# A change to a kernel

A Trainium2 kernel in raw Bass for eight cores. Each change is traced through the code before it is run; then its result is given, and at the end why.

## The inputs

From the reference program:

~~~python
kernel_name = 'mk_adaln_d1_jaxref_1024_5a232f'
~~~

The reference program's inputs, by name, type and shape, before any split over the cores:

~~~text
L0_attn_x: float32 [8, 4096, 1024]
L0_attn_norm1_w: float32 [1024]
L0_attn_norm1_b: float32 [1024]
L0_attn_wq: float32 [1024, 1024]
L0_attn_bq: float32 [1024]
L0_attn_wk: float32 [1024, 1024]
L0_attn_bk: float32 [1024]
L0_attn_wv: float32 [1024, 1024]
L0_attn_bv: float32 [1024]
L0_attn_wg: float32 [1024, 1024]
L0_attn_bg: float32 [1024]
L0_attn_wo: float32 [1024, 1024]
L0_attn_bo: float32 [1024]
L0_attn_gn_w: float32 [1024]
L0_attn_gn_b: float32 [1024]
L0_attn_norm2_w: float32 [1024]
L0_attn_norm2_b: float32 [1024]
L0_attn_w_in: float32 [1024, 5460]
L0_attn_b_in: float32 [5460]
L0_attn_w_out: float32 [2730, 1024]
L0_attn_b_out: float32 [1024]
L0_ffn_gamma1: float32 [1024]
L0_ffn_Wq: float32 [1024, 1024]
L0_ffn_bq: float32 [1024]
L0_ffn_Wdown: float32 [1024, 64]
L0_ffn_bdown: float32 [64]
L0_ffn_Wup: float32 [64, 2048]
L0_ffn_bup: float32 [2048]
L0_ffn_Wo: float32 [1024, 1024]
L0_ffn_bo: float32 [1024]
L0_ffn_gamma2: float32 [1024]
L0_ffn_Wg: float32 [1024, 8]
L0_ffn_bg: float32 [8]
L0_ffn_We: float32 [8, 1024, 1024]
L0_c: float32 [8, 1024]
L0_wmod: float32 [1024, 6144]
~~~

## The kernel

This version passes the check below. Parts that the changes do not touch are left out, as marked.

~~~python
import contextlib
import numpy as np
import concourse.bass as bass
import concourse.mybir as mybir
from concourse.bass_utils import run_bass_kernel_spmd
F32 = mybir.dt.float32
BF16 = mybir.dt.bfloat16
AF = mybir.ActivationFunctionType
ALU = mybir.AluOpType
AXL = mybir.AxisListType
D = 1024
NCH = 8
H = 16
HD = 64
T = 4096
TT = 256
NT = T // TT
CB = 128
NHID = 2730
NPD = 2816
NPC = 22
EPS1 = 1e-5
EPSR = 1e-6
INVD = 1.0 / D
def _gamma():
    return 1.0 - 2.0 ** (-5.0 - np.arange(H, dtype=np.float64))
def host_consts():
    gam = _gamma()
    n = np.arange(CB, dtype=np.float64)
    DT = np.zeros((128, H * 128), np.float32)
    for h in range(H):
        j, hh = h // 2, h % 2
        DT[:, (hh * 8 + j) * 128:(hh * 8 + j + 1) * 128] = np.tril(
            gam[h] ** (n[:, None] - n[None, :])).T.astype(np.float32)
    GCOLW = np.zeros((128, 1024), np.float32)
    for h in range(H):
        GCOLW[:, h * 64:(h + 1) * 64] = (
            gam[h] ** (127.0 - n)).astype(np.float32)[:, None]
    GROW = np.zeros((128, 8 * 128), np.float32)
    for j in range(8):
        GROW[0:64, j * 128:(j + 1) * 128] = (gam[2 * j] ** (n + 1)).astype(np.float32)[None, :]
        GROW[64:128, j * 128:(j + 1) * 128] = (gam[2 * j + 1] ** (n + 1)).astype(np.float32)[None, :]
    GBLK = np.zeros((128, 8), np.float32)
    for h in range(H):
        GBLK[64 * (h % 2):64 * (h % 2 + 1), h // 2] = np.float32(gam[h] ** 128)
    tok = np.arange(128) % 4
    qmask = np.where(tok[:, None] == tok[None, 0:64], 0.0, -1e30).astype(np.float32)
    return dict(DTc=DT, GROWc=GROW, GCOLWc=GCOLW, GBLKc=GBLK,
                identc=np.eye(128, dtype=np.float32), qmaskc=qmask)
def fmv(v):
    return np.ascontiguousarray(np.asarray(v, np.float32).reshape(-1, 128).T)
def permute_w_in(w_in, b_in):
    wu, wg = w_in[:, :NHID], w_in[:, NHID:]
    bu, bg = b_in[:NHID], b_in[NHID:]
    wp = np.zeros((D, 2 * NPD), np.float32)
    bp = np.zeros((1, 2 * NPD), np.float32)
    for j in range(NPC):
        lo, hi = j * 128, min((j + 1) * 128, NHID)
        wd = hi - lo
        if wd > 0:
            wp[:, 256 * j:256 * j + wd] = wu[:, lo:hi]
            wp[:, 256 * j + 128:256 * j + 128 + wd] = wg[:, lo:hi]
# ... lines 63 to 65 left out
class InTurn:
# ... lines 67 to 71 left out
    def go(self, ins, name):
        ins.then_inc(self.sems[name], 1)
        self.count[name] = self.count.get(name, 0) + 1
        self.name = name
    def settle(self):
        self.engine.wait_ge(self.sems[self.name], self.count[self.name])
    def __call__(self, ins, name):
        self.go(ins, name)
        self.settle()
def build(nc):
# ... lines 82 to 86 left out
    W_h = {k: din(k, [D, D]) for k in ("wq", "wk", "wv", "wg", "wo")}
# ... lines 88 to 90 left out
    fWdown_h = din("fWdown", [D, HD])
    fWup_h = din("fWup", [HD, 3 * D])
# ... lines 93 to 95 left out
    FMV = {"w1": NCH, "b1": NCH, "w2": NCH, "b2": NCH, "bq": NCH, "bk": NCH, "bg": NCH, "gnw": NCH,
           "gnb": NCH, "gamma1": NCH, "gamma2": NCH, "cuv": 2 * NPC, "f_bq": NCH, "f_bup": 3 * NCH}
    fmv_h = {k: din("fm_" + k, [128, n]) for k, n in FMV.items()}
    fbdown_h = din("fm_f_bdown", [HD, 1])
# ... lines 100 to 111 left out
    MODS = ("sa", "A", "ga", "sb", "B", "gb")
# ... lines 113 to 118 left out
    S = Semaphores()
# ... lines 120 to 124 left out
        S.part = name
# ... lines 126 to 128 left out
    def sb(name, shape, dt, stack):
        return stack.enter_context(nc.sbuf_tensor(name, list(shape), dt))
    NSUB = T // 128
    identb = sb("identb", [128, 128], BF16, big)
    fmt = {k: sb("v_" + k, [128, n], F32, big) for k, n in FMV.items()}
    fbdown = sb("v_fbdown", [HD, 1], F32, big)
# ... lines 135 to 140 left out
    pb = [big.enter_context(nc.psum_tensor(f"pb{i}", [128, 512], F32)) for i in range(8)]
    fm = lambda k: fmt[k]
    wst = contextlib.ExitStack()
    wsb = {k: sb("w_" + k, [128, NCH * D], BF16, wst) for k in W_h}
    DTc = sb("sb_DTc", [128, H * 128], BF16, wst)
    GROWc = sb("sb_GROWc", [128, 8 * 128], BF16, wst)
    GCOLW = sb("sb_GCOLW", [128, D], BF16, wst)
    GBLK = sb("GBLK", [128, 8], F32, wst)
    mods = {k: sb("mod_" + k, [128, D], F32, wst) for k in ("sa", "A")}
    st = contextlib.ExitStack()
    for k in ("ga", "sb", "B", "gb"):
        mods[k] = sb("mod_" + k, [128, D], F32, st)
# ... lines 153 to 167 left out
    def s_sync(e):
# ... lines 169 to 175 left out
        for k in FMV:
            e.dma_start(out=fm(k)[:], in_=fmv_h[k]).then_inc(S["small"], 16)
        e.dma_start(out=fbdown[:], in_=fbdown_h).then_inc(S["small"], 16)
        e.dma_start(out=GBLK[:], in_=cons_h["GBLKc"]).then_inc(S["small"], 16)
        for i, k in enumerate(MODS):
            if i >= 2:
# ... lines 182 to 184 left out
                e.dma_start(out=mod_s[i], in_=mods[k][:]).then_inc(S["modst"], 16)
        e.wait_ge(S["modst"], 16 * 4)
        e.wait_ge(S["small"], 16 * (2 + len(FMV)))
    def s_pool(e):
        for k in ("wq", "wk", "wv", "wg", "wo"):
            e.dma_start(out=wsb[k][:].rearrange("p (c n) -> p c n", n=D),
                        in_=W_h[k].rearrange("(c p) n -> p c n", p=128)).then_inc(S["w_ld"], 16)
        for dst, src in ((DTc, cons_h["DTc"]), (GROWc, cons_h["GROWc"]), (GCOLW, cons_h["GCOLWc"]),
                         (identb, cons_h["identc"])):
            e.dma_start(out=dst[:], in_=src).then_inc(S["w_ld"], 16)
        e.wait_ge(S["w_ld"], 16 * 9)
    def s_act(e):
        do = act_turn.on(e)
        e.wait_ge(S["cvec"], 16)
        do(e.activation(out=siluc[:], in_=c_sb[:], func=AF.Silu), "siluc")
        for s in range(3):
            strip_load(e, s, 4, 8, "stripA")
        for s in range(12):
            e.wait_ge(S["mod_mm"], s + 1)
            k = MODS[s // 2]
            do.go(e.activation(out=mods[k][:, 512 * (s % 2):512 * (s % 2 + 1)], in_=pb[s % 4][:],
                               func=AF.Identity,
                               bias=np.float32(1.0 if k in ("A", "B") else 0.0)), "modE")
            if s + 3 < 12:
                strip_load(e, s + 3, 4, 8, "stripA")
    def s_dve(e):
        do = dve_turn.on(e)
        e.wait_ge(S["siluc"], 1)
        do(e.tensor_copy(out=crep[:].rearrange("p (k m) -> p k m", m=128),
                         in_=siluc[:].unsqueeze(2).broadcast_to([128, 8, 128])), "crep")
        do(e.memset(onesel[:], 0.0), "va")
        for p in (0, 32, 64, 96):
            do(e.memset(onesel[p:p + 1, :], 1.0), "va")
        do(e.memset(browA[:], 0.0), "va")
        do(e.memset(browB[:], 0.0), "va")
        e.wait_ge(S["rowld"], 16 * 6)
        for k, f in (("bv", browf), ("bo", browf), ("b_out", browf2)):
            t, p = brows[k]
            hi, lo = slice(p, p + 1), slice(p + 32, p + 33)
            do(e.tensor_copy(out=t[hi, :], in_=f[hi, :]), "va")
            do(e.tensor_copy(out=brhi[lo, :], in_=f[lo, :]), "va")
            do(e.tensor_tensor(out=t[lo, :], in0=f[lo, :], in1=brhi[lo, :], op=ALU.subtract), "va")
        e.wait_ge(S["small"], 16 * (2 + len(FMV)))
        do(e.tensor_scalar_mul(out=fm("bq")[:], in0=fm("bq")[:], scalar1=0.125), "va")
        do(e.tensor_scalar_mul(out=fm("f_bq")[:], in0=fm("f_bq")[:], scalar1=0.125), "va")
        for i, k in ((2, "ga"), (5, "gb")):
            e.wait_ge(S["modE"], 2 * i + 2)
            m = mods[k][:]
            do(e.tensor_scalar(out=sgn[:], in0=m, scalar1=0.0, scalar2=2.0, op0=ALU.is_ge,
                               op1=ALU.mult), "va")
            do(e.scalar_tensor_tensor(out=m, in0=m, scalar=-1.0, in1=m, op0=ALU.mult, op1=ALU.max), "va")
            do(e.tensor_scalar_max(out=m, in0=m, scalar1=0.25), "va")
            do(e.scalar_tensor_tensor(out=m, in0=sgn[:], scalar=-1.0, in1=m, op0=ALU.add,
                                      op1=ALU.mult), "clamp")
# ... lines 239 to 242 left out
            e.wait_ge(S["stripA" + str(s % 3)], 16 * (s // 3 + 1))
            if s >= 4:
                e.wait_ge(S["modE"], s - 3)
            for k in range(NCH):
                mm = e.matmul(pb[s % 4][:], crep[:, 128 * k:128 * (k + 1)],
                              wstrips[s % 3][:, 512 * k:512 * (k + 1)],
                              start=(k == 0), stop=(k == NCH - 1))
            mm.then_inc(S["mod_mm"], 1)
    with nc.Block() as blk:
        blk.sync(s_sync)
        blk.gpsimd(s_pool)
        blk.vector(s_dve)
        blk.scalar(s_act)
        blk.tensor(s_pe)
    st.close()
    next_part("r")
    p1s = contextlib.ExitStack()
# ... lines 260 to 266 stand in the diff
    vt = [sb("r_vt%d" % i, [128, D], BF16, p1s) for i in range(3)]
    spt = sb("r_spt", [128, H * 128], BF16, p1s)
    Kd = sb("r_Kd", [128, D], BF16, p1s)
    Qt = sb("r_Qt", [128, D], BF16, p1s)
    G = sb("r_G", [128, 512], F32, p1s)
    Gbd = sb("r_Gbd", [128, D], BF16, p1s)
    sqb = sb("r_sqb", [128, D], F32, p1s)
# ... lines 274 to 281 stand in the diff
    SLOTS = range(-7, NSUB + 3)
    tiled = lambda s: (s // 2 + 1, s % 2)
    sub_ok = lambda n: 0 <= n < NSUB
    tile_ok = lambda tau: 0 <= tau < NT
    ring_of, ring_wo, places = [], [], 0
    for s in SLOTS:
        tau, k = tiled(s)
        if tile_ok(tau):
# ... lines 290 to 307 stand in the diff
            if sub_ok(n):
                e.wait_ge(S["xb"], 2 * n + 2)
                e.dma_start(out=xb_s[128 * n:128 * (n + 1), :], in_=hs[n % NH][:],
                            ).then_inc(S["xbst%d" % (n % NH)], 16)
        for i in range(NH):
            e.wait_ge(S["xbst%d" % i], 16 * (NSUB // NH))
    def p1_pe(e):
        ring = []
        def ring_bank(freed):
            g = len(ring)
            if g >= 2:
                e.wait_ge(S[ring[g - 2][0]], ring[g - 2][1])
            ring.append(freed)
            return pb[2 + g % 2]
        def scores(s, half):
            q, k = tv(qf[s // 2 % 2]), tv(kf[s // 2 % 2])
            t0 = 128 * (s % 2)
            e.wait_ge(S["pE"], 28 * (s // 2) + 16)
            if 4 * s + 2 * half:
                e.wait_ge(S["sp"], 4 * s + 2 * half)
            for jj in range(4):
                j = 4 * half + jj
                for hh in range(2):
                    mm = e.matmul(pb[hh][:, 128 * jj:128 * (jj + 1)],
                                  k[64 * hh:64 * (hh + 1), j, t0:t0 + 128],
                                  q[64 * hh:64 * (hh + 1), j, t0:t0 + 128],
                                  start=True, stop=True, tile_position=(64 * hh, 0))
# ... lines 335 to 359 stand in the diff
                                  start=(kc == 0), stop=(kc == NCH - 1))
                mm.then_inc(S["pj"], 1)
        def project_v(tau):
            xv = tv(xnT[tau % 2])
            for i in range(4):
                b, hf = i // 2, i % 2
                bank = ring_bank(("pE", 28 * tau + 16 + i + 1))
                for kc in range(NCH):
                    e.matmul(bank[:, 0:512], xv[:, kc, 128 * b:128 * (b + 1)],
                             wv_["wv"][:, kc, 512 * hf:512 * (hf + 1)], start=(kc == 0), stop=False)
# ... lines 370 to 378 stand in the diff
                tr = e.transpose(pb[4][:].bitcast(BF16)[:, 128 * j:128 * (j + 1)],
                                 tv(kf[s // 2 % 2])[:, j, 128 * (s % 2):128 * (s % 2 + 1)], identb[:])
            tr.then_inc(S["kT"], 1)
        def output(n):
            w = wf[:].rearrange("p (c t) -> p c t", t=128)
            e.wait_ge(S["gt"], n + 1)
            for hf in range(2):
                bank = ring_bank(("xb", 2 * n + hf + 1))
                for c in range(NCH):
                    e.matmul(bank[:, 0:512], w[:, c, :], wv_["wo"][:, c, 512 * hf:512 * (hf + 1)],
                             start=(c == 0), stop=False)
# ... lines 390 to 399 stand in the diff
            tr.then_inc(S["gT"], 1)
        def retention(s):
            v = vt[s % 3][:]
            e.wait_ge(S["sp"], 4 * s + 4)
# ... lines 404 to 410 stand in the diff
                e.matmul(bank[:, o:o + 128], Qt[:, 128 * j:128 * (j + 1)], Gbd[:, 128 * j:128 * (j + 1)],
                         start=True, stop=False)
                for hh in range(2):
                    mm = e.matmul(bank[:, o + 64 * hh:o + 64 * (hh + 1)],
                                  spt[:, 128 * (8 * hh + j):128 * (8 * hh + j + 1)],
                                  v[:, 128 * j + 64 * hh:128 * j + 64 * (hh + 1)],
                                  start=False, stop=(hh == 1))
# ... lines 418 to 423 stand in the diff
                    mm = e.matmul(pb[4][64 * hh:64 * (hh + 1), 64 * j:64 * (j + 1)], Kd[:, o:o + 64],
                                  v[:, o:o + 64], start=True, stop=True, tile_position=(0, 64 * hh))
            mm.then_inc(S["GU"], 1)
        e.wait_ge(S["zero"], 1)
        for s in SLOTS:
            tau, k = tiled(s)
            if sub_ok(s):
# ... lines 431 to 447 stand in the diff
                retention(s)
    def p1_act(e):
        do = act_turn.on(e)
        pe_group = {}
        def evict(out, n, func, **kw):
            g = pe_group["n"] = pe_group.get("n", 0) + 1
# ... lines 454 to 565 stand in the diff
                o = 128 * (8 * hh + 4 * half)
                e.wait_ge(S["St"], 4 * s + 2 * half + 2)
                do.go(e.tensor_tensor(out=spt[:, o:o + 512], in0=pb[hh][:], in1=DTc[:, o:o + 512],
                                      op=ALU.mult), "sp")
        for s in SLOTS:
            n = s - 1
            if sub_ok(n):
                if n:
                    e.wait_ge(S["Gb"], 2 * n)
                do(e.tensor_tensor(out=G[:].rearrange("p (j c) -> p j c", c=HD),
                                   in0=G[:].rearrange("p (j c) -> p j c", c=HD),
                                   in1=GBLK[:].unsqueeze(2).broadcast_to([128, 8, HD]), op=ALU.mult), "va")
                e.wait_ge(S["GU"], n + 1)
                do.go(e.tensor_tensor(out=G[:], in0=G[:], in1=pb[4][:], op=ALU.add), "G")
            if sub_ok(s):
# ... lines 581 to 594 stand in the diff
                for hf in range(2):
                    do.go(e.reduce_sum(out=gst[:, 8 * hf:8 * (hf + 1)],
                                       in_=pb[6 + hf][:].rearrange("p (h d) -> p h d", d=HD),
                                       axis=AXL.X), "gs")
                e.wait_ge(S["gq"], 2 * n + 2)
                do(e.reduce_sum(out=gst[:, 16:32], in_=sqb[:].rearrange("p (h d) -> p h d", d=HD),
                                axis=AXL.X), "va")
                do(e.tensor_scalar_mul(out=gst[:, 0:16], in0=gst[:, 0:16], scalar1=-1.0 / HD), "va")
# ... lines 603 to 619 stand in the diff
                    e.wait_ge(S["GU"], s)
# ... lines 621 to 626 stand in the diff
                    e.wait_ge(S["wo"], 2 * n + hf + 1)
# ... lines 628 to 663 stand in the diff
        blk.scalar(p1_act)
        blk.tensor(p1_pe)
    p1s.close()
    wst.close()
    next_part("f")
    p2s = contextlib.ExitStack()
    TT2 = 512
    NT2 = T // TT2
    winp_sb = sb("winp_sb", [128, NCH * 2 * NPD], BF16, p2s)
    wout_sb = sb("wout_sb", [128, NPC * D], BF16, p2s)
    garep = sb("garep", [128, D], F32, p2s)
    xb2 = [sb("xb2_%d" % i, [128, D], F32, p2s) for i in range(4)]
    nr2 = [sb("nr2_%d" % i, [128, D], BF16, p2s) for i in range(4)]
    xt2 = sb("xt2", [128, NCH * TT2], BF16, p2s)
    su2 = [sb("su2_%d" % i, [128, TT2], BF16, p2s) for i in range(2)]
    s_bf = sb("s_bf", [128, NPC * TT2], BF16, p2s)
# ... lines 680 to 689 left out
    def p2_sync(e):
# ... lines 691 to 709 left out
        for t in range(NT2):
# ... lines 711 to 713 left out
            for h in range(8 * t, 8 * t + 8):
                e.wait_ge(S["x1"], h + 1)
                e.dma_start(out=half(x1_s, h), in_=xo2[h % 3][:]).then_inc(S["x1st%d" % (h % 3)], 16)
                if h + 2 < 2 * NSUB:
                    load_residual(h + 2)
        for i in range(3):
            e.wait_ge(S["x1st%d" % i], 16 * len(range(i, 2 * NSUB, 3)))
# ... lines 721 to 727 left out
    def p2_pe(e):
        def norm_transposes(t, fills):
            for f in fills:
                if f == 0:
                    e.wait_ge(S["nrm"], 4 * (t + 1))
                if 4 * t + f >= 2:
                    e.wait_ge(S["xTE"], 2 * (4 * t + f - 1))
                for c in range(2):
                    for i in range(4):
                        tr = e.transpose(
                            pb[4 + f % 2][:].bitcast(BF16)[:, 512 * c + 128 * i:512 * c + 128 * (i + 1)],
                            nr2[i][:, 128 * (2 * f + c):128 * (2 * f + c + 1)], identb[:])
                tr.then_inc(S["xT"], 1)
        def output(t, i):
# ... lines 742 to 746 left out
            for hf in range(2):
# ... lines 748 to 753 left out
                e.matmul(bank[:, 0:512], sel_rows("b_out"), bias_rows("b_out", hf),
                         start=False, stop=True).then_inc(S["wo"], 1)
        norm_transposes(0, range(4))
        for t in range(NT2):
            e.wait_ge(S["xTE"], 8 * (t + 1))
# ... lines 759 to 770 left out
            if t + 1 < NT2:
                norm_transposes(t + 1, range(2))
            output(t, 0)
            if t + 1 < NT2:
                norm_transposes(t + 1, range(2, 4))
            for i in range(1, 4):
                output(t, i)
    def p2_act(e):
        do = act_turn.on(e)
        def rstd(t):
            e.wait_ge(S["bn"], 4 * (t + 1))
            if t:
                e.wait_ge(S["nrm"], 4 * t)
            do(e.activation(out=ln2[:], in_=mv2[:].rearrange("p (i k) -> p i k", k=2)[:, :, 1],
                            func=AF.Ln, bias=np.float32(EPS1)), "aa")
            do.go(e.activation(out=rs2[:], in_=ln2[:], func=AF.Exp, scale=np.float32(-0.5)), "rs")
        def norm_out(t):
            if t:
                e.wait_ge(S["uv"], 2 * NPC * t)
            for f in range(4):
                e.wait_ge(S["xT"], 4 * t + f + 1)
                for c in range(2):
                    ch = 2 * f + c
                    do.go(e.activation(out=xt2v[:, ch, :],
                                       in_=pb[4 + f % 2][:].bitcast(BF16)[:, 512 * c:512 * (c + 1)],
                                       func=AF.Identity, scale=fm("w2")[:, ch:ch + 1],
                                       bias=fm("b2")[:, ch:ch + 1]), "xTE")
        rstd(0)
        norm_out(0)
        for t in range(NT2):
            for j in range(NPC):
# ... lines 802 to 805 left out
                do.go(e.activation(out=su2[m % 2][:], in_=pb[2 * (j % 2)][:, 0:TT2], func=AF.Silu,
                                   bias=fm("cuv")[:, 2 * j:2 * j + 1]), "su")
# ... lines 808 to 811 left out
    def p2_dve(e):
        do = dve_turn.on(e)
        def stats(n):
            i = n % 4
            e.wait_ge(S["xb%d" % i], 16 * (n // 4 + 1))
            if n >= 4:
                e.wait_ge(S["rs"], n // 4)
            for hf in range(2):
                do(e.bn_stats(out=bst2[:, 6 * hf:6 * (hf + 1)],
                              in_=xb2[i][:, 512 * hf:512 * (hf + 1)]), "va")
            do(e.bn_aggr(out=mv2[:, 2 * i:2 * i + 2], in_=bst2[:]), "bn")
        def normalise(n):
            i = n % 4
            e.wait_ge(S["rs"], n // 4 + 1)
            if n >= 4:
                e.wait_ge(S["xT"], 4 * (n // 4))
            do.go(e.tensor_scalar(out=nr2[i][:], in0=xb2[i][:], scalar1=mv2[:, 2 * i:2 * i + 1],
                                  scalar2=rs2[:, i:i + 1], op0=ALU.subtract, op1=ALU.mult), "nrm")
        for i in range(4):
            stats(i)
        for i in range(4):
            normalise(i)
        for t in range(NT2):
            if t:
                e.wait_ge(S["wo"], 8 * t)
            for j in range(NPC):
# ... lines 838 to 840 left out
                do.go(e.scalar_tensor_tensor(out=sv3[:, j, :], in0=pb[2 * (j % 2) + 1][:, 0:TT2],
                                             scalar=fm("cuv")[:, 2 * j + 1:2 * j + 2],
                                             in1=su2[m % 2][:], op0=ALU.add, op1=ALU.mult), "sv")
                if t + 1 < NT2 and j in (2, 4, 6, 8):
                    stats(4 * (t + 1) + j // 2 - 1)
                if t + 1 < NT2 and j in (14, 16, 18, 20):
                    normalise(4 * (t + 1) + j // 2 - 7)
            for h in range(8 * t, 8 * t + 8):
                o, cols = xo2[h % 3][:], slice(512 * (h % 2), 512 * (h % 2 + 1))
# ... lines 850 to 852 left out
                e.wait_ge(S["wo"], h + 1)
                do(e.tensor_tensor(out=o, in0=pb[6 + h % 2][:, 0:512], in1=o, op=ALU.add), "ps")
                do(e.tensor_tensor(out=o, in0=o, in1=garep[:, cols], op=ALU.mult), "va")
                e.wait_ge(S["xr%d" % (h % 2)], 16 * (h // 2 + 1))
                do.go(e.tensor_tensor(out=o, in0=o, in1=xr2[h % 2][:], op=ALU.add), "x1")
# ... lines 858 to 869 left out
    fWd_sb = sb("fWd_sb", [128, NCH * HD], BF16, p3s)
    fWu_sb = sb("fWu_sb", [HD, 3 * D], BF16, p3s)
# ... lines 872 to 878 left out
    hrs = [sb("hr%d" % i, [128, D], BF16, p3s) for i in range(4)]
    hnT = [sb("hnT%d" % i, [128, NCH * TT], BF16, p3s) for i in range(2)]
    Qs = [sb("Qs%d" % i, [128, NCH * TT], BF16, p3s) for i in range(2)]
    Kc = [sb("Kc%d" % i, [128, 2 * NCH * TT], BF16, p3s) for i in range(2)]
    Vf = sb("Vf", [128, NCH * TT], BF16, p3s)
    VT = [sb("VT%d" % i, [128, NCH * TT], BF16, p3s) for i in range(2)]
    z_bf = sb("z_bf", [HD, TT], BF16, p3s)
# ... lines 886 to 890 left out
    bst = sb("bst", [128, 12], F32, p3s)
    mv = sb("mv", [128, 4 * 2], F32, p3s)
# ... lines 893 to 898 left out
    wdv = fWd_sb[:].rearrange("p (c n) -> p c n", n=HD)
# ... lines 900 to 902 left out
    SLOTS = range(-6, NSUB + 1)
    tiled = lambda s: (s // 2 + 1, s % 2)
    def p3_sync(e):
# ... lines 906 to 909 left out
        for s in SLOTS:
            n = s + 6
            if n < NSUB:
# ... lines 913 to 921 left out
        for i in range(7):
            e.wait_ge(S["xf3st%d" % i], 16 * len(range(i, NSUB, 7)))
    def p3_pe(e):
        def head_transposes(tau):
            for b in range(2):
                if tau:
                    e.wait_ge(S["vTE3"], 2 * tau)
                for c in range(4):
                    for k in range(2):
# ... lines 931 to 933 left out
                        tr = e.transpose(
                            pb[4 + 3 * b][:].bitcast(BF16)[:, 256 * c + 128 * k:256 * c + 128 * (k + 1)],
                            hrs[s % 4][:, 128 * (4 * b + c):128 * (4 * b + c + 1)], identb[:])
# ... lines 937 to 989 left out
        def values(s):
# ... lines 991 to 993 left out
            e.wait_ge(S["hTE3"], 8 * min(s // 2 + 2, NT))
            if s:
                e.wait_ge(S["xf3"], 2 * s)
            for g in range(8):
                vo = 128 * (8 * (s % 2) + g)
                for par in range(2):
                    for sw in range(2):
                        vc, pc = vo + 64 * (par ^ sw), 64 * (8 * par + g) + 32 * sw
                        for q4 in range(4):
                            rows = slice(32 * q4, 32 * (q4 + 1))
# ... lines 1004 to 1032 left out
    def p3_act(e):
        do = act_turn.on(e)
# ... lines 1035 to 1043 left out
        def project_out(tau, k):
# ... lines 1045 to 1048 left out
            if k == 0:
                e.wait_ge(S["pj3"], n + 1)
                do.go(e.activation(out=z_bf[:], in_=pb[2 + n % 2][0:HD, 0:TT], func=AF.Identity,
                                   bias=fbdown[:]), "pE3")
# ... lines 1053 to 1057 left out
            for j in range(4 * k, 4 * k + 4):
                e.wait_ge(S["pj3"], n + 1)
                quads = lambda bank: bank[:, 0:TT].rearrange("p (q t) -> p q t", t=4)
                do.go(e.activation(out=qv3[:, :, j], in_=quads(pb[2 + n % 2]), func=AF.Identity,
                                   scale=np.float32(0.125), bias=fm("f_bq")[:, j:j + 1]), "pE3")
                n += 1
                for kind in range(3):
                    e.wait_ge(S["pj3"], n + 1)
                    dst = vv3[:, :, j] if kind == 2 else kv3[:, :, kind, j]
                    do.go(e.activation(out=dst, in_=quads(pb[2 + n % 2]), func=AF.Identity,
                                       bias=fm("f_bup")[:, 8 * kind + j:8 * kind + j + 1]), "pE3")
# ... lines 1069 to 1076 left out
        for s in SLOTS:
# ... lines 1078 to 1090 left out
            if 0 <= s + 4 < NSUB:
# ... lines 1092 to 1094 left out
                do(e.activation(out=sq_junk[:], in_=hbs[n % 7][:], func=AF.Square,
                                accum_out=ssq3[:, i:i + 1]), "aa")
                do(e.activation(out=ln3[:, i:i + 1], in_=ssq3[:, i:i + 1], func=AF.Ln,
                                scale=np.float32(INVD), bias=np.float32(EPSR)), "aa")
                do(e.activation(out=rho3[:, i:i + 1], in_=ln3[:, i:i + 1], func=AF.Exp,
                                scale=np.float32(-0.5)), "aa")
                if n >= 4:
                    e.wait_ge(S["hT3"], 2 * ((n - 4) // 2 + 1))
                do.go(e.activation(out=hrs[i][:], in_=hbs[n % 7][:], func=AF.Copy,
                                   scale=rho3[:, i:i + 1]), "hr3")
            if 0 <= s + 5 < NSUB:
# ... lines 1106 to 1108 left out
                do(e.activation(out=ln3[:, 4 + i:5 + i], in_=mv[:, 2 * i + 1:2 * i + 2], func=AF.Ln,
                                bias=np.float32(EPS1)), "aa")
                do.go(e.activation(out=rstd3[:, i:i + 1], in_=ln3[:, 4 + i:5 + i], func=AF.Exp,
                                   scale=np.float32(-0.5)), "rs3")
    def p3_dve(e):
        do = dve_turn.on(e)
# ... lines 1115 to 1183 left out
        do = pool_turn.on(e)
# ... lines 1185 to 1293 left out
    def p4_act(e):
        do = act_turn.on(e)
        for m in range(NM):
            e.wait_ge(S["xf4_%d" % (m % 2)], 16 * (m // 2 + 1))
            a = accs[m % 2]
            for i in range(4):
                if m:
                    e.wait_ge(S["hT4"], 8 * m)
                do.go(e.activation(out=hr4[i][:], in_=a[:, D * i:D * (i + 1)], func=AF.Square,
                                   accum_out=ssq4[:, i:i + 1]), "aa")
            do.settle()
            do(e.activation(out=ln4[:], in_=ssq4[:], func=AF.Ln, scale=np.float32(INVD),
                            bias=np.float32(EPSR)), "aa")
            do(e.activation(out=rho4[:], in_=ln4[:], func=AF.Exp, scale=np.float32(-0.5)), "aa")
            for i in range(4):
                do.go(e.activation(out=hr4[i][:], in_=a[:, D * i:D * (i + 1)], func=AF.Copy,
                                   scale=rho4[:, i:i + 1]), "hr4")
# ... lines 1311 to 1321 left out
    def p4_dve(e):
        do = dve_turn.on(e)
        def softmax(m):
            gv = gates[m % 2][:].rearrange("p (i e) -> p i e", e=8)
# ... lines 1326 to 1355 left out
        do = pool_turn.on(e)
# ... lines 1357 to 1385 left out
def make_shared(inputs):
# ... lines 1387 to 1391 left out
    return dict(
        wmod=g("L0_wmod"),
        wq=g("L0_attn_wq"), wk=g("L0_attn_wk"), wv=g("L0_attn_wv"),
        wg=g("L0_attn_wg"), wo=g("L0_attn_wo"),
# ... lines 1396 to 1424 left out
~~~

## The check

Each version is built for the chip and then run in the instruction-level simulator with its race detector on. The run must end, and the outputs must be finite and agree with the reference within bounds. A version can fail by a data race, a semaphore race, a deadlock, NaN or inf, wrong values, a read of memory that it has not written, or a refusal by the build. The simulator fills memory that was never written with NaN and refuses most reads of bytes that still belong to an earlier tile.

## Change 1, to the kernel above

~~~diff
--- before.py
+++ after.py
@@ -260,7 +260,7 @@
     xs = [sb("r_xs%d" % i, [128, D], F32, p1s) for i in range(2)]
     NH = 8
     hs = [sb("r_hs%d" % i, [128, D], F32, p1s) for i in range(NH)]
-    hrs = [sb("r_hrs%d" % i, [128, D], BF16, p1s) for i in range(4)]
+    hrs = [sb("r_hrs%d" % i, [128, D], BF16, p1s) for i in range(2)]
     xnT = [sb("r_xnT%d" % i, [128, NCH * TT], BF16, p1s) for i in range(2)]
     qf, kf, gf = ([sb("r_%s%d" % (k, i), [128, NCH * TT], BF16, p1s) for i in range(2)]
                   for k in ("qf", "kf", "gf"))
@@ -274,8 +274,8 @@
     gnb = sb("r_gnb", [128, D], BF16, p1s)
     wf = sb("r_wf", [128, D], BF16, p1s)
     bst = sb("r_bst", [128, 12], F32, p1s)
-    mv = sb("r_mv", [128, 8], F32, p1s)
-    sm1 = sb("r_sm1", [128, 4 * 8], F32, p1s)
+    mv = sb("r_mv", [128, 2 * 4], F32, p1s)
+    sm1 = sb("r_sm1", [128, 1], F32, p1s)
     gst = sb("r_gst", [128, 6 * 16], F32, p1s)
     wv_ = {k: wsb[k][:].rearrange("p (c n) -> p c n", n=D) for k in wsb}
     tv = lambda t: t[:].rearrange("p (c t) -> p c t", t=TT)
@@ -290,18 +290,19 @@
             n = 8 if k == 0 else 4
             ring_of += range(places, places + n)
             places += n
-        if sub_ok(s - 2):
-            ring_wo += range(places, places + 2)
-            places += 2
-        if tile_ok(tau):
-            ring_of += range(places, places + 8)
-            places += 8
+        for hf in range(2):
+            if tile_ok(tau):
+                ring_of += range(places, places + 4)
+                places += 4
+            if hf == 0 and sub_ok(s - 2):
+                ring_wo += range(places, places + 2)
+                places += 2
     def p1_sync(e):
         for s in SLOTS:
             n = s + 7
             if sub_ok(n):
                 if n >= 2:
-                    e.wait_ge(S["h"], n - 1)
+                    e.wait_ge(S["hx"], n - 1)
                 e.dma_start(out=xs[n % 2][:], in_=x_h[128 * n:128 * (n + 1), :],
                             ).then_inc(S["xl%d" % (n % 2)], 16)
             n = s - 2
@@ -335,25 +336,25 @@
                     if jj == 3:
                         mm.then_inc(S["St"], 1)
         def norm_transposes(tau):
-            s = 2 * tau - 2
+            s = 2 * tau - 3
             for b in range(2):
-                if b == 0 and s >= 1:
-                    e.wait_ge(S["G"], s)
-                if b == 1 and s >= 2:
+                if b == 0 and sub_ok(s - 2):
                     e.wait_ge(S["gTE"], 8 * (s - 1))
+                if b == 1 and sub_ok(s):
+                    e.wait_ge(S["kd"], s + 1)
                 for c in range(4):
                     for k in range(2):
                         n = 2 * tau + k
                         if b + c == 0:
                             e.wait_ge(S["n2"], n + 1)
                         tr = e.transpose(
-                            pb[4 + b][:].bitcast(BF16)[:, 256 * c + 128 * k:256 * c + 128 * (k + 1)],
-                            hrs[n % 4][:, 128 * (4 * b + c):128 * (4 * b + c + 1)], identb[:])
+                            pb[5 - b][:].bitcast(BF16)[:, 256 * c + 128 * k:256 * c + 128 * (k + 1)],
+                            hrs[n % 2][:, 128 * (4 * b + c):128 * (4 * b + c + 1)], identb[:])
                 tr.then_inc(S["xT"], 1)
-        def project_fm(tau, key, base):
+        def project_fm(tau, key, base, groups):
             xv = tv(xnT[tau % 2])
             e.wait_ge(S["xTE"], 8 * (tau + 1))
-            for j in range(NCH):
+            for j in groups:
                 bank = ring_bank(("pE", 28 * tau + base + j + 1))
                 for kc in range(NCH):
                     mm = e.matmul(bank[:, 0:TT], wv_[key][:, kc, 128 * j:128 * (j + 1)], xv[:, kc, :],
@@ -370,9 +371,7 @@
                 e.matmul(bank[:, 0:512], sel_rows("bv"), bias_rows("bv", hf),
                          start=False, stop=True).then_inc(S["pj"], 1)
         def key_transposes(s):
-            tau, k = tiled(s)
-            if tile_ok(tau) and k == 0:
-                e.wait_ge(S["xTE"], 8 * tau + 4)
+            e.wait_ge(S["xTE"], 8 * min((s + 1) // 2 + 1, NT))
             if s:
                 e.wait_ge(S["G"], s)
             for j in range(NCH):
@@ -390,10 +389,10 @@
                 e.matmul(bank[:, 0:512], sel_rows("bo"), bias_rows("bo", hf),
                          start=False, stop=True).then_inc(S["wo"], 1)
         def gate_transposes(n):
-            e.wait_ge(S["gn"], 16 * (n + 1))
+            e.wait_ge(S["gn"], n + 1)
             if n:
                 e.wait_ge(S["gTE"], 8 * n)
-            e.wait_ge(S["xTE"], 8 * min((n + 1) // 2 + 2, NT))
+            e.wait_ge(S["xTE"], 8 * min(n // 2 + 2, NT))
             for c in range(NCH):
                 tr = e.transpose(pb[5][:].bitcast(BF16)[:, 128 * c:128 * (c + 1)],
                                  gnb[:, 128 * c:128 * (c + 1)], identb[:])
@@ -404,7 +403,7 @@
             e.wait_ge(S["qt"], s + 1)
             e.wait_ge(S["pE"], 28 * (s // 2) + 20)
             if s:
-                e.wait_ge(S["gn"], 16 * s)
+                e.wait_ge(S["gx"], 2 * s)
                 e.wait_ge(S["Gb"], 2 * s)
             for j in range(NCH):
                 bank, o = pb[6 + j // 4], 128 * (j % 4)
@@ -418,6 +417,7 @@
                 if j % 4 == 3:
                     mm.then_inc(S["I"], 1)
             e.wait_ge(S["kd"], s + 1)
+            e.wait_ge(S["xTE"], 8 * min((s + 1) // 2 + 1, NT))
             for j in range(NCH):
                 for hh in range(2):
                     o = 128 * j + 64 * hh
@@ -431,17 +431,20 @@
                 scores(s, 0)
             if tile_ok(tau):
                 if k == 0:
-                    norm_transposes(tau)
-                    project_fm(tau, "wq", 0)
+                    project_fm(tau, "wq", 0, range(NCH))
                 else:
                     project_v(tau)
             if sub_ok(s):
                 key_transposes(s)
                 scores(s, 1)
+            if tile_ok(tau):
+                project_fm(tau, *(("wk", 8) if k == 0 else ("wg", 20)), range(4))
+            if k == 1 and tile_ok(tau + 1):
+                norm_transposes(tau + 1)
             if sub_ok(s - 2):
                 output(s - 2)
             if tile_ok(tau):
-                project_fm(tau, *(("wk", 8) if k == 0 else ("wg", 20)))
+                project_fm(tau, *(("wk", 8) if k == 0 else ("wg", 20)), range(4, NCH))
             if sub_ok(s - 1):
                 gate_transposes(s - 1)
             if sub_ok(s):
@@ -454,112 +457,95 @@
             e.wait_ge(S["pj"], g)
             bank = pb[2 + ring_of[g - 1] % 2]
             do.go(e.activation(out=out, in_=bank[:, 0:n], func=func, **kw), "pE")
-        def normalise(n, h):
-            do.go(e.activation(out=gnb[:, 64 * h:64 * (h + 1)],
-                               in_=pb[6 + h // 8][:, 64 * (h % 8):64 * (h % 8 + 1)], func=AF.Identity,
-                               scale=gst[:, 64 + h:65 + h], bias=gst[:, 80 + h:81 + h]), "gn")
         for s in SLOTS:
             tau, k = tiled(s)
             p = tau % 2
-            n = s - 2
+            n = s + 4
+            m = mv[:, 4 * ((s - 1) % 2):4 * ((s - 1) % 2 + 1)]
+            if sub_ok(n) or sub_ok(n + 1):
+                var = m.rearrange("p (a b) -> p a b", b=2)[:, :, 1]
+                if sub_ok(n + 1):
+                    e.wait_ge(S["vx"], n + 2)
+                if sub_ok(n):
+                    e.wait_ge(S["vh"], n + 1)
+                do(e.activation(out=var, in_=var, func=AF.Ln, bias=np.float32(EPS1)), "aa")
+                do(e.activation(out=var, in_=var, func=AF.Exp, scale=np.float32(-0.5)), "rs")
             if sub_ok(n):
-                w = wf[:].rearrange("p (c t) -> p c t", t=128)
-                e.wait_ge(S["gT"], n + 1)
-                if n:
-                    e.wait_ge(S["wo"], 2 * n)
-                for c in range(NCH):
-                    do.go(e.activation(out=w[:, c, :],
-                                       in_=pb[5][:].bitcast(BF16)[:, 128 * c:128 * (c + 1)],
-                                       func=AF.Identity, scale=fm("gnw")[:, c:c + 1],
-                                       bias=fm("gnb")[:, c:c + 1]), "gTE")
-            if tile_ok(tau) and k == 0:
-                xv = tv(xnT[p])
-                if tau >= 2:
-                    e.wait_ge(S["pj"], 28 * (tau - 1))
-                for b in range(2):
-                    e.wait_ge(S["xT"], 2 * tau + b + 1)
-                    for c in range(4):
-                        do.go(e.activation(out=xv[:, 4 * b + c, :],
-                                           in_=pb[4 + b][:].bitcast(BF16)[:, 256 * c:256 * (c + 1)],
-                                           func=AF.Identity, scale=fm("w1")[:, 4 * b + c:4 * b + c + 1],
-                                           bias=fm("b1")[:, 4 * b + c:4 * b + c + 1]), "xTE")
+                do(e.activation(out=sm1[:], in_=m[:, 0:1], func=AF.Copy, scale=m[:, 1:2]), "aa")
+                do(e.activation(out=sm1[:], in_=sm1[:], func=AF.Copy, scale=np.float32(-1.0)), "aa")
+                if n >= 2:
+                    e.wait_ge(S["xT"], 2 * (n // 2))
+                do(e.activation(out=hrs[n % 2][:], in_=hs[n % NH][:], func=AF.Identity,
+                                scale=m[:, 1:2], bias=sm1[:]), "n2")
+            if tile_ok(tau) and tau >= 2:
+                if k == 0:
+                    e.wait_ge(S["St"], 8 * (tau - 1))
+                    e.wait_ge(S["qt"], 2 * (tau - 1))
+                    e.wait_ge(S["kT"], 2 * (tau - 1))
+                else:
+                    e.wait_ge(S["GU"], 2 * tau - 1)
+            for j in range(NCH):
+                if tile_ok(tau) and k == 0:
+                    evict(tv(qf[p])[:, j, :], TT, AF.Identity, scale=np.float32(0.125),
+                          bias=fm("bq")[:, j:j + 1])
+                if tile_ok(tau) and k == 1 and j % 2 == 1:
+                    i = j // 2
+                    evict(vt[(2 * tau + i // 2) % 3][:, 512 * (i % 2):512 * (i % 2 + 1)], 512, AF.Copy)
+                n = s - 2
+                if sub_ok(n):
+                    if j == 0:
+                        e.wait_ge(S["gT"], n + 1)
+                        if n:
+                            e.wait_ge(S["wo"], 2 * n)
+                    do.go(e.activation(out=wf[:, 128 * j:128 * (j + 1)],
+                                       in_=pb[5][:].bitcast(BF16)[:, 128 * j:128 * (j + 1)],
+                                       func=AF.Identity, scale=fm("gnw")[:, j:j + 1],
+                                       bias=fm("gnb")[:, j:j + 1]), "gTE")
+                n = s - 1
+                if sub_ok(n) and j == 3:
+                    if n:
+                        e.wait_ge(S["gn"], n)
+                    for hf in range(2):
+                        e.wait_ge(S["gs"], 2 * n + hf + 1)
+                        do.go(e.activation(out=sqb[:, 512 * hf:512 * (hf + 1)], in_=pb[6 + hf][:],
+                                           func=AF.Square), "gq")
+                if sub_ok(n) and j == 6:
+                    e.wait_ge(S["gv"], n + 1)
+                    do(e.activation(out=gst[:, 48:64], in_=gst[:, 48:64], func=AF.Ln,
+                                    bias=np.float32(EPS1)), "aa")
+                    do.go(e.activation(out=gst[:, 64:80], in_=gst[:, 48:64], func=AF.Exp,
+                                       scale=np.float32(-0.5)), "gr")
             n = s - 1
-            if sub_ok(n):
-                if n:
-                    e.wait_ge(S["gv"], n)
-                for hf in range(2):
-                    e.wait_ge(S["gs"], 2 * n + hf + 1)
-                    do.go(e.activation(out=sqb[:, 512 * hf:512 * (hf + 1)], in_=pb[6 + hf][:],
-                                       func=AF.Square), "gq")
-                if n + 1 < NSUB:
-                    e.wait_ge(S["G"], n + 1)
-                    for hh in range(2):
-                        rows = slice(64 * hh, 64 * (hh + 1))
-                        do.go(e.activation(
-                            out=Gbd[rows, :].rearrange("p (j c) -> p j c", c=128)[:, :, 64 * hh:64 * (hh + 1)],
-                            in_=G[rows, :].rearrange("p (j c) -> p j c", c=64), func=AF.Copy), "Gb")
-            if tile_ok(tau):
-                if k == 0:
-                    if tau >= 2:
-                        e.wait_ge(S["St"], 8 * (tau - 1))
-                        e.wait_ge(S["qt"], 2 * (tau - 1))
-                        e.wait_ge(S["kT"], 2 * (tau - 1))
-                    for j in range(NCH):
-                        evict(tv(qf[p])[:, j, :], TT, AF.Identity, scale=np.float32(0.125),
-                              bias=fm("bq")[:, j:j + 1])
-                else:
-                    if tau >= 2:
-                        e.wait_ge(S["GU"], 2 * tau - 1)
-                        e.wait_ge(S["gt"], 2 * (tau - 1))
-                    for i in range(4):
-                        evict(vt[(2 * tau + i // 2) % 3][:, 512 * (i % 2):512 * (i % 2 + 1)], 512, AF.Copy)
-            if sub_ok(n):
-                e.wait_ge(S["gv"], n + 1)
-                do(e.activation(out=gst[:, 48:64], in_=gst[:, 48:64], func=AF.Ln,
-                                bias=np.float32(EPS1)), "aa")
-                do.go(e.activation(out=gst[:, 64:80], in_=gst[:, 48:64], func=AF.Exp,
-                                   scale=np.float32(-0.5)), "gr")
+            if sub_ok(n) and n + 1 < NSUB:
+                e.wait_ge(S["G"], n + 1)
+                for hh in range(2):
+                    rows = slice(64 * hh, 64 * (hh + 1))
+                    do.go(e.activation(
+                        out=Gbd[rows, :].rearrange("p (j c) -> p j c", c=128)[:, :, 64 * hh:64 * (hh + 1)],
+                        in_=G[rows, :].rearrange("p (j c) -> p j c", c=64), func=AF.Copy), "Gb")
             for j in range(NCH):
                 if tile_ok(tau):
                     if k == 0:
                         evict(tv(kf[p])[:, j, :], TT, AF.Identity, bias=fm("bk")[:, j:j + 1])
                     else:
+                        if j == 0 and tau >= 2:
+                            e.wait_ge(S["gt"], 2 * (tau - 1))
                         evict(tv(gf[p])[:, j, :], TT, AF.Silu, bias=fm("bg")[:, j:j + 1])
-                if sub_ok(n):
-                    if j == 0:
-                        e.wait_ge(S["gm"], n + 1)
-                        if n:
-                            e.wait_ge(S["gT"], n)
-                    normalise(n, 2 * j)
-                    normalise(n, 2 * j + 1)
-            n = s + 5
-            if sub_ok(n):
-                m = sm1[:, 8 * (n % 4):8 * (n % 4 + 1)]
-                e.wait_ge(S["h"], n + 1)
-                if n >= 4:
-                    e.wait_ge(S["xT"], 2 * ((n - 4) // 2 + 1))
-                do.go(e.activation(out=hrs[n % 4][:], in_=hs[n % NH][:], func=AF.Square,
-                                   accum_out=m[:, 1:2]), "ssq")
-            n = s + 4
-            if sub_ok(n):
-                m = sm1[:, 8 * (n % 4):8 * (n % 4 + 1)]
-                e.wait_ge(S["v"], n + 1)
-                do(e.activation(out=m[:, 5:6], in_=m[:, 4:5], func=AF.Ln, bias=np.float32(EPS1)), "aa")
-                do(e.activation(out=m[:, 6:7], in_=m[:, 5:6], func=AF.Exp, scale=np.float32(-0.5)), "aa")
-                do(e.activation(out=m[:, 7:8], in_=m[:, 2:3], func=AF.Copy, scale=m[:, 6:7]), "aa")
-                do.go(e.activation(out=hrs[n % 4][:], in_=hs[n % NH][:], func=AF.Identity,
-                                   scale=m[:, 6:7], bias=m[:, 7:8]), "n2")
-            n = s + 6
-            if sub_ok(n):
-                i = n % 4
-                e.wait_ge(S["bn"], n + 1)
-                do(e.activation(out=mv[:, 2 * i + 1:2 * i + 2], in_=mv[:, 2 * i + 1:2 * i + 2], func=AF.Ln,
-                                bias=np.float32(EPS1)), "aa")
-                do.go(e.activation(out=mv[:, 2 * i + 1:2 * i + 2], in_=mv[:, 2 * i + 1:2 * i + 2],
-                                   func=AF.Exp, scale=np.float32(-0.5)), "rs")
+                if j == 3 and k == 1 and tile_ok(tau + 1):
+                    xv = tv(xnT[(tau + 1) % 2])
+                    if tau >= 1:
+                        e.wait_ge(S["pj"], 28 * tau)
+                    for b in range(2):
+                        e.wait_ge(S["xT"], 2 * (tau + 1) + b + 1)
+                        for c in range(4):
+                            do.go(e.activation(out=xv[:, 4 * b + c, :],
+                                               in_=pb[5 - b][:].bitcast(BF16)[:, 256 * c:256 * (c + 1)],
+                                               func=AF.Identity, scale=fm("w1")[:, 4 * b + c:4 * b + c + 1],
+                                               bias=fm("b1")[:, 4 * b + c:4 * b + c + 1]), "xTE")
     def p1_dve(e):
         do = dve_turn.on(e)
         do(e.memset(G[:], 0.0), "va")
+        do(e.memset(mv[:], 1.0), "va")
         do(e.memset(Gbd[:], 0.0), "zero")
         def masked(s, half):
             for hh in range(2):
@@ -581,14 +567,6 @@
                 if s:
                     e.wait_ge(S["I"], 2 * s)
                 masked(s, 0)
-            n = s - 2
-            if sub_ok(n):
-                w = wf[:].rearrange("p (c t) -> p c t", t=128)
-                e.wait_ge(S["gTE"], 8 * (n + 1))
-                e.wait_ge(S["pE"], 28 * (n // 2 + 1))
-                do.go(e.tensor_tensor(out=w, in0=w,
-                                      in1=tv(gf[n // 2 % 2])[:, :, 128 * (n % 2):128 * (n % 2 + 1)],
-                                      op=ALU.mult), "gt")
             n = s - 1
             if sub_ok(n):
                 e.wait_ge(S["I"], 2 * n + 2)
@@ -603,17 +581,37 @@
                 do(e.tensor_mul(out=gst[:, 32:48], in0=gst[:, 0:16], in1=gst[:, 0:16]), "va")
                 do.go(e.scalar_tensor_tensor(out=gst[:, 48:64], in0=gst[:, 16:32], scalar=1.0 / HD,
                                              in1=gst[:, 32:48], op0=ALU.mult, op1=ALU.subtract), "gv")
+            n = s - 2
+            if sub_ok(n):
+                w = wf[:].rearrange("p (c t) -> p c t", t=128)
+                e.wait_ge(S["gTE"], 8 * (n + 1))
+                e.wait_ge(S["pE"], 28 * (n // 2 + 1))
+                do.go(e.tensor_tensor(out=w, in0=w,
+                                      in1=tv(gf[n // 2 % 2])[:, :, 128 * (n % 2):128 * (n % 2 + 1)],
+                                      op=ALU.mult), "gt")
             if sub_ok(s):
                 e.wait_ge(S["pE"], 28 * (s // 2) + 16)
                 do.go(e.tensor_tensor(out=Qt[:].rearrange("p (c t) -> p c t", t=128),
                                       in0=tv(qf[s // 2 % 2])[:, :, 128 * (s % 2):128 * (s % 2 + 1)],
                                       in1=GROWc[:].rearrange("p (c t) -> p c t", t=128),
                                       op=ALU.mult), "qt")
+            n = s - 1
             if sub_ok(n):
                 e.wait_ge(S["gr"], n + 1)
+                do(e.tensor_mul(out=gst[:, 80:96], in0=gst[:, 0:16], in1=gst[:, 64:80]), "va")
+                for hf in range(2):
+                    do.go(e.tensor_tensor(
+                        out=sqb[:, 512 * hf:512 * (hf + 1)].rearrange("p (h d) -> p h d", d=HD),
+                        in0=pb[6 + hf][:].rearrange("p (h d) -> p h d", d=HD),
+                        in1=gst[:, 64 + 8 * hf:72 + 8 * hf].unsqueeze(2).broadcast_to([128, 8, HD]),
+                        op=ALU.mult), "gx")
+                do.settle()
                 if n:
-                    e.wait_ge(S["gn"], 16 * n)
-                do.go(e.tensor_mul(out=gst[:, 80:96], in0=gst[:, 0:16], in1=gst[:, 64:80]), "gm")
+                    e.wait_ge(S["gT"], n)
+                do.go(e.tensor_tensor(out=gnb[:].rearrange("p (h d) -> p h d", d=HD),
+                                      in0=sqb[:].rearrange("p (h d) -> p h d", d=HD),
+                                      in1=gst[:, 80:96].unsqueeze(2).broadcast_to([128, H, HD]),
+                                      op=ALU.add), "gn")
             if sub_ok(s):
                 e.wait_ge(S["kT"], s + 1)
                 if s:
@@ -621,6 +619,23 @@
                 do.go(e.tensor_tensor(out=Kd[:], in0=pb[4][:].bitcast(BF16), in1=GCOLW[:],
                                       op=ALU.mult), "kd")
                 masked(s, 1)
+            n = s + 5
+            m = mv[:, 4 * (s % 2):4 * (s % 2 + 1)]
+            if sub_ok(n):
+                x = mv[:, 4 * ((s - 1) % 2):4 * ((s - 1) % 2 + 1)]
+                e.wait_ge(S["rs"], n + 1)
+                if n >= NH:
+                    e.wait_ge(S["xbst%d" % (n % NH)], 16 * (n // NH))
+                do(e.scalar_tensor_tensor(out=hs[n % NH][:], in0=xs[n % 2][:], scalar=x[:, 2:3],
+                                          in1=mods["A"][:], op0=ALU.subtract, op1=ALU.mult), "hx")
+                do(e.scalar_tensor_tensor(out=hs[n % NH][:], in0=hs[n % NH][:], scalar=x[:, 3:4],
+                                          in1=mods["sa"][:], op0=ALU.mult, op1=ALU.add), "va")
+                if n >= 2:
+                    e.wait_ge(S["n2"], n - 1)
+                for hf in range(2):
+                    do(e.bn_stats(out=bst[:, 6 * hf:6 * (hf + 1)],
+                                  in_=hs[n % NH][:, 512 * hf:512 * (hf + 1)]), "va")
+                do(e.bn_aggr(out=m[:, 0:2], in_=bst[:]), "vh")
             n = s - 2
             if sub_ok(n):
                 for hf in range(2):
@@ -628,36 +643,15 @@
                     hh = hs[n % NH][:, 512 * hf:512 * (hf + 1)]
                     do.go(e.tensor_tensor(out=hh, in0=pb[2 + ring_wo[2 * n + hf] % 2][:], in1=hh,
                                           op=ALU.add), "xb")
-            n = s + 4
-            if sub_ok(n):
-                m = sm1[:, 8 * (n % 4):8 * (n % 4 + 1)]
-                e.wait_ge(S["ssq"], n + 1)
-                do(e.tensor_scalar_mul(out=m[:, 2:3], in0=m[:, 0:1], scalar1=-INVD), "va")
-                do(e.tensor_mul(out=m[:, 3:4], in0=m[:, 2:3], in1=m[:, 2:3]), "va")
-                do.go(e.scalar_tensor_tensor(out=m[:, 4:5], in0=m[:, 1:2], scalar=INVD, in1=m[:, 3:4],
-                                             op0=ALU.mult, op1=ALU.subtract), "v")
-            n = s + 5
-            if sub_ok(n):
-                i, m = n % 4, sm1[:, 8 * (n % 4):8 * (n % 4 + 1)]
-                e.wait_ge(S["rs"], n + 1)
-                if n >= NH:
-                    e.wait_ge(S["xbst%d" % (n % NH)], 16 * (n // NH))
-                if n >= 4:
-                    e.wait_ge(S["n2"], n - 3)
-                do(e.scalar_tensor_tensor(out=hs[n % NH][:], in0=xs[n % 2][:],
-                                          scalar=mv[:, 2 * i:2 * i + 1], in1=mods["A"][:],
-                                          op0=ALU.subtract, op1=ALU.mult), "va")
-                do.go(e.scalar_tensor_tensor(out=hs[n % NH][:], in0=hs[n % NH][:],
-                                             scalar=mv[:, 2 * i + 1:2 * i + 2], in1=mods["sa"][:],
-                                             op0=ALU.mult, op1=ALU.add, accum_out=m[:, 0:1]), "h")
             n = s + 6
             if sub_ok(n):
-                i = n % 4
                 e.wait_ge(S["xl%d" % (n % 2)], 16 * (n // 2 + 1))
                 for hf in range(2):
                     do(e.bn_stats(out=bst[:, 6 * hf:6 * (hf + 1)],
                                   in_=xs[n % 2][:, 512 * hf:512 * (hf + 1)]), "va")
-                do(e.bn_aggr(out=mv[:, 2 * i:2 * i + 2], in_=bst[:]), "bn")
+                if n >= 2:
+                    e.wait_ge(S["rs"], n - 1)
+                do(e.bn_aggr(out=m[:, 2:4], in_=bst[:]), "vx")
     with nc.Block() as blk:
         blk.sync(p1_sync)
         blk.vector(p1_dve)
~~~

### Trace

1. The hunks, in order.
- Buffers: `hrs` goes from four tiles to two. `mv` becomes two blocks of four columns (mean and var of h, then of x). `sm1` shrinks to one column. SBUF use falls.
- Ring table: each second projection splits 4 + 4, with the two output places between. `p1_sync` waits on `hx` instead of `h`.
- `norm_transposes` moves to slot 2·tau−3, with b=0 on pb[5] and b=1 on pb[4]. Its waits become `gTE` and `kd`.
- `key_transposes`, `gate_transposes` and `retention` get new `xTE`, `gn` and `gx` counts.
- PE slot order: first four wk/wg groups, norm transposes of tau+1 (odd slots), output, last four groups.
- ACT: reordered; LayerNorm rstd for h and x is computed together; group-norm apply leaves ACT.
- DVE: `mv` memset; gx/gn apply; h statistics by `bn_stats`; new `hx`, `vh`, `vx`; `gt` moved.

2. Ring table. PE in slot s takes wq 8 or wv 4, then groups 0–3, output 2, groups 4–7. The table adds 8 or 4, then `hf == 0`: 4 and `ring_wo` 2, then `hf == 1`: 4. These agree. The order of `evict` calls is still 8, 8, 4, 8 per tile, so the pE offsets 0, 8, 16, 20 hold.

3. The `mv` blocks. DVE slot s writes block s%2: h of sub s+5 in columns 0:2 and x of sub s+6 in columns 2:4. ACT slot s+1 uses block s%2 with n=s+5 and n+1=s+6, a match.
- First trip: DVE slot −6 writes x of sub 0 in block 0, vx=1. ACT slot −5 waits vx≥1 and takes Ln/Exp of columns 1 and 3. Column 1 holds the memset's 1.0, so it is finite. rs=1.
- DVE slot −5 waits rs≥1, reads `x` = block 0 and writes h of sub 0 in block 1.
- Last: ACT slot 27 has n=31 only. Column 3 of block 0 holds an old positive rstd, and Ln and Exp of it are finite. Its last reader, DVE slot 25, precedes vh=32 in DVE order.

4. Could DVE overwrite a block still being read? Columns 0:2 are rewritten after `e.wait_ge(S["n2"], n - 1)`, which says ACT finished sub n−2, the block's previous user. Columns 2:4 are rewritten after rs≥n−1, which covers the ACT pass two slots back. DVE's own reads were settled by `do(...)`. This closes.

5. h and x buffers. Load n into `xs[n%2]` waits hx≥n−1, so the multiply of sub n−2, the last reader of those bytes, is done. hx is raised by the first of the two operations, and only that one reads `xs`. `sm1` holds mean·rstd, then its negative, each settled. The result is (h−mean)·rstd. Two `hrs` tiles: n2 of sub n waits xT≥2·(n//2), so both halves of the earlier tile have been transposed. For n=2 this is xT≥2, from PE slot −3, while ACT is in slot −2.

6. Group norm. `gst[0:16]` is −mean, so `gst[80:96]` = −mean·rstd. `sqb` = pb·rstd, then the bias is added into `gnb`. Each DVE operation has at most one PSUM input, and the broadcast form already serves `GBLK`. The next square into `sqb` waits gn≥n. `gnb` waits gT≥n. Retention waits gx≥2s before writing pb[6] and pb[7], and gx itself follows gq and gr. No reader of these banks is left out.

7. pb[5] and pb[4] before the norm transposes. Slot 3 (tile 3): b=0 waits gTE≥16, sub 1's gate data evicted. b=1 waits kd≥4, so key transposes of sub 3 have been consumed. In slots −1 and 1, b=0 has no gTE wait, but `project_fm` for wq in slots −2 and 0 waited xTE≥8 and xTE≥16, so the previous tile was evicted. This closes.

8. Overwriting the norm transposes. Slot 1 runs `norm_transposes(2)`, whose eviction ends at xTE=24. `gate_transposes(0)` waits 8·min(0+2,16)=16, and `retention(1)` waits 8·min(1+1,16)=16. Both counts are one tile short. Do pb[5] and pb[4] get overwritten early?
- Between them PE runs `project_fm(tau, "wg", 20, range(4, NCH))`. Group j=6 takes the bank of j=4 and waits for j=4's pE; j=7 waits for j=5's.
- ACT issues tile 2's eight evictions at `if j == 3`, after `evict` of j=3 and before j=4. The Trainium skill's TensorE page states that ACT is strict FIFO, so j=4's increment comes after those reads.
- Every slot that both norms and gates has tile_ok(tau), up to s=27 with tau=14, so the wg groups are there.
The short counts are redundant.

9. Even slots. `key_transposes(0)` waits xTE≥8 while tile 1 needs 16. `project_fm(1, "wq", ...)` earlier in that slot waits xTE≥16. At s=2, wq of tile 2 waits 24. At s=31 the min gives 128. This closes directly.

10. Deadlock, slot s odd.
- PE at norm b=1 waits kd(s). DVE reaches kd after masked half 0, gs, gq, gv, gt(s−2), qt, gr, gx and gn.
- From PE these need scores half 0, I(s−1), gT(s−1 and earlier subs) and kT(s), all earlier on PE's queue.
- From ACT they need the first loop up to j=6, whose evictions are wv groups already projected, and gTE of sub s−2.
- ACT's j==3 stop in the second loop waits xT, which needs n2 of sub s+4 from ACT's own slot top; that needs vh and vx of DVE slot s−1.
- PE groups 0–3 need pE of j=0 and j=1, after ACT passes gt≥2(tau−1)=s−1; DVE supplies gt of sub s−2 before kd.
- Groups 4 and 5 wait xb of sub s−2, which DVE reaches after hx (rs from ACT's slot top). Sync slot s−1 issued the load of sub s+6 after hx≥s+5, from DVE slot s−1.
No cycle appears.

11. Reused tiles. `xnT` of tile tau+1 waits pj≥28·tau, so tile tau−1 is finished. `gf` waits gt≥2(tau−1). `vt` waits GU≥2·tau−1, freeing sub s−1 in slot s=2·tau−1. `qf` and `kf` keep their waits. `hs` sub n waits for the store of sub n−8. `wf` is rewritten after wo≥2n.

12. Forecast. The riskiest access is `retention(s)` and `gate_transposes` writing pb[4] and pb[5] over the norm transposes with an `xTE` count one tile short. It is closed by the ring wait on pE of wg groups 4 and 5 together with ACT's in-order completion. The remaining doubt is whether the detector credits that same-engine order. A pass is expected.

Verdict before the run: it passes the check (chance of passing: 84 in 100).

### Result

The version passed the check. It also gave the right result on a Trainium2 chip.

## Why change 1 passed

A near version deadlocked:

~~~text
DeadlockException: Deadlock detected!
simulate(): machine quiescent with 5 timeline(s) still parked — deadlock:
  Core 0: ACT waits for DVE, DVE waits for ACT.
  Core 0: ACT is stuck at I-3013 (EventSemaphore, just before kernel.py:492): r_gt (Sem132) is 1 and must be >= 2. DVE I-849 (TensorTensor, kernel.py:588) would add 1, but comes 20 instructions after I-829, where DVE is stuck; 30 more instructions would add to it.
  Core 0: DVE is stuck at I-829 (EventSemaphore, just before kernel.py:561): r_gq (Sem126) is 4 and must be >= 6. ACT I-3026 (Activation, kernel.py:502) would add 1, but comes 13 instructions after I-3013, where ACT is stuck; 59 more instructions would add to it.
[cut]
~~~

From that version to this one (the hunks that bear on the fault; 9 others are left out):

~~~diff
--- before.py
+++ after.py
@@ -476,5 +485,4 @@
                 else:
                     e.wait_ge(S["GU"], 2 * tau - 1)
-                    e.wait_ge(S["gt"], 2 * (tau - 1))
             for j in range(NCH):
                 if tile_ok(tau) and k == 0:
@@ -515,4 +529,6 @@
                         evict(tv(kf[p])[:, j, :], TT, AF.Identity, bias=fm("bk")[:, j:j + 1])
                     else:
+                        if j == 0 and tau >= 2:
+                            e.wait_ge(S["gt"], 2 * (tau - 1))
                         evict(tv(gf[p])[:, j, :], TT, AF.Silu, bias=fm("bg")[:, j:j + 1])
                 if j == 3 and k == 1 and tile_ok(tau + 1):
~~~

The place that the near version broke is ACT's wait on `gt` before `gf` is rewritten. In slot 3 (tile 2) it asks for `gt` ≥ 2, the multiply of sub 1. DVE issues that multiply in slot 3 after `e.wait_ge(S["gq"], 2 * n + 2)` with n=2, so after `gq` ≥ 6, and after `gTE` ≥ 16. ACT raises both in its first loop of slot 3.

The near version waits above that loop. Its run shows the cycle: ACT has `r_gt` at 1 and needs 2, DVE has `r_gq` at 4 and needs 6, and each increment lies behind the other's wait.

The passing version drops that wait and puts `if j == 0 and tau >= 2: e.wait_ge(S["gt"], 2 * (tau - 1))` in the second loop. By then ACT has issued the `gTE`, `gq` and `gr` work, and the wait still stands before the first eviction into `gf`.

The message puts `gt` 20 instructions after the `gq` wait; this version has it sooner, right after `gv`. That alone is not enough: it still follows `gq`, and even first in the slot it would need `gTE` 16 (not run). The rule comes from the code and the message: an in-order queue must not wait for a count that depends on its own later instructions.

The trace in hindsight. The forecast was right. Step 10 decided it: it put ACT's first loop through j=6 and `gTE` of sub s−2 before `gt` ≥ s−1, the order whose reversal deadlocked. It did not say that the place of this wait was the narrow point, and step 12 ranked another access as riskiest.

Step 4 is false in one phrase, "the ACT pass two slots back". `rs` ≥ n−1 = s+5 is reached by ACT slot s−1, one slot back, which handles what DVE wrote in slot s−2. The conclusion holds: that pass is the one over this block, and DVE has already waited for `rs` ≥ s+6 in slot s.

Step 10 is also false where it lists `gT` of sub s−1 as needed and earlier on PE's queue. DVE's `gn` and ACT's `gTE` of sub s−2 wait for `gT` ≥ s−1, which sub s−2 raises in PE slot s−1; `gate_transposes(s - 1)` comes after the norm transposes in slot s. Nothing before `kd` needs it, so the conclusion stands. The other counts recompute. The result settles the doubt in step 12: the detector accepted the ring wait with ACT's order for pb[4] and pb[5].

To carry over. When a change moves work between two in-order engines, check each wait against what its producer must first receive from the waiting engine in the same slot, and place the wait after those instructions but before the overwrite it guards.
